# A change to a kernel

A Trainium2 kernel in raw Bass. Each change is traced through the code before it is run; then its result is given, and at the end why.

## The inputs

The reference program's inputs, by name, type and shape:

~~~text
x: float32 [8, 256, 128]
ctx_1024: float32 [8, 256, 128]
g_xattn: float32 [4]
g_ffn: float32 [4]
L0_xattn_Wq: float32 [128, 128]
L0_xattn_bq: float32 [128]
L0_xattn_Wk: float32 [128, 128]
L0_xattn_bk: float32 [128]
L0_xattn_Wv: float32 [128, 128]
L0_xattn_bv: float32 [128]
L0_xattn_Wo: float32 [128, 128]
L0_xattn_bo: float32 [128]
L0_ffn_Wr: float32 [128, 8]
L0_ffn_br: float32 [8]
L0_ffn_W_up: float32 [4, 128, 341]
L0_ffn_b_up: float32 [4, 341]
L0_ffn_W_down: float32 [8, 341, 128]
L0_ffn_b_down: float32 [8, 128]
L1_xattn_ln_gamma: float32 [128]
L1_xattn_ln_beta: float32 [128]
L1_xattn_w_q: float32 [128, 1024]
L1_xattn_w_kv: float32 [128, 2048]
L1_xattn_w_out: float32 [1024, 128]
L1_xattn_b_out: float32 [128]
L1_xattn_gate: float32 [1]
L1_ffn_W_fc: float32 [512, 128]
L1_ffn_ln_w: float32 [512]
L1_ffn_ln_b: float32 [512]
L1_ffn_W_proj: float32 [128, 512]
L2_xattn_Wq: float32 [128, 128]
L2_xattn_Wk: float32 [128, 128]
L2_xattn_Wv: float32 [128, 128]
L2_xattn_Wp: float32 [128, 128]
L2_xattn_bp: float32 [128]
L2_ffn_W1: float32 [8, 128, 512]
L2_ffn_b1: float32 [8, 512]
L2_ffn_W2: float32 [8, 512, 128]
L2_ffn_b2: float32 [8, 128]
L2_ffn_Wr: float32 [128, 8]
L2_ffn_br: float32 [8]
L3_xattn_W_proj: float32 [128, 128]
L3_xattn_b_proj: float32 [128]
L3_ffn_router_w: float32 [128, 8]
L3_ffn_up_w: float32 [8, 128, 512]
L3_ffn_down_w: float32 [8, 512, 128]
~~~

## The kernel

This version passes the check below. Parts that the changes do not touch are left out, as marked.

~~~python
import numpy as np
import concourse.bass as bass
from concourse import mybir
from contextlib import ExitStack
F32 = mybir.dt.float32
F32R = mybir.dt.float32r
BF16 = mybir.dt.bfloat16
I32 = mybir.dt.int32
ALU = mybir.AluOpType
ACT = mybir.ActivationFunctionType
AX = mybir.AxisListType
P = 128
B, S, D = 8, 256, 128
TPB = S // P
NT = B * TPB
H = 16
DH = D // H
HU = H // 2
WINDOW = 64
# ... lines 20 to 25 left out
RING = 4
PROBS = 6
NEG = -1e30
LN_EPS = 1e-5
class Chip:
    def __init__(self, nc, ctx, arrays):
        self.nc, self.ctx, self.a = nc, ctx, arrays
        self.sublayer_sems, self.spent_sems = [], []
        sb = self.sb
# ... lines 35 to 38 left out
        self.ones = sb("ones", [P, P])
# ... lines 40 to 42 left out
        self.banks = [ctx.enter_context(nc.psum_tensor(f"bank{i}", [P, 512], F32)) for i in range(8)]
    def sb(self, name, shape, dt=F32):
        return self.ctx.enter_context(self.nc.sbuf_tensor(name, shape, dt))
# ... lines 46 to 58 left out
def need(eng, sem, value):
    if value > 0:
        eng.wait_ge(sem, value)
def row(v):
    return v.rearrange("(a n) -> a n", a=1)
def col(v):
    return v.rearrange("(n a) -> n a", a=1)
def start_block(c, weights, mask):
# ... lines 67 to 73 left out
    with ExitStack() as own:
        sb = lambda n, s: own.enter_context(nc.sbuf_tensor(n, s, F32))
# ... lines 76 to 80 left out
        with nc.Block() as block:
            @block.sync
            def _(sp):
# ... lines 84 to 87 left out
                for sem, dst, src in weights:
                    sp.dma_start(dst, src).then_inc(sem, 16)
            @block.gpsimd
            def _(g):
                g.memset(c.ones[:], 1.0).then_inc(const, 1)
# ... lines 93 to 95 left out
                g.affine_select(out=c.ident[:], in_=c.ones[:], compare_op=ALU.is_equal, fill=0.0, base=0,
                                pattern=[[-1, P]], channel_multiplier=1).then_inc(const, 1)
                g.wait_ge(const, 4)
                g.tensor_copy(c.identb[:], c.ident[:]).then_inc(const, 1)
                for q in range(NC):
                    part = slice(CH * q, CH * (q + 1))
                    g.wait_ge(stats, 2 * CH * (q + 1))
                    g.tensor_scalar(ve[:, part], mv[:, part, 1], LN_EPS, None, ALU.add).then_inc(rstd_ready, 1)
# ... lines 104 to 115 left out
            def _(v):
# ... lines 117 to 123 left out
                def normalise(q):
# ... lines 125 to 128 left out
                    for t in range(CH * q, CH * (q + 1)):
                        v.tensor_scalar(xn[:, q % 2, t % CH, :], c.x[:, t, :], mv[:, t, 0:1], rstd[:, t:t + 1],
                                        ALU.subtract, ALU.mult).then_inc(xn_ready, 1)
# ... lines 132 to 144 left out
def attention(c, L, w, gate, window=0, rope=False, next_loads=()):
    nc = c.nc
    W = P + window if window else S
    lo = [0, S - W]
    scale = float(1.0 / np.sqrt(DH))
    NPS, TPS, PA, PB, OPB, MISC = c.banks[0:2], c.banks[2:4], c.banks[4], c.banks[5], c.banks[6], c.banks[7]
    U = 2 * B
    SHIFT_ROW = 3 * DH
    stack_loads = lambda u: 16 * (7 * (u // 2 + 1) - min(u // 2 + 1, RING // 2))
    pre = f"L{L}_"
    sem = lambda n: c.sublayer_sem(pre + n)
# ... lines 156 to 168 stand in the diff
        ct = sb("ct", [P, 2, S])
        parts = sb("parts", [P, 4, S], F32R)
        kf = sb("kf", [P, 3, S]) if rope else None
        vt = sb("vt", [P, 2, TPB, D]) if rope else None
        QS = sb("q_stack", [P, RING, HU, S], F32R)
        KS = sb("k_stack", [P, RING, HU, S], F32R)
        q_cleared, k_cleared = sem("q_stack_cleared"), sem("k_stack_cleared")
# ... lines 176 to 182 stand in the diff
        cnT = sb("cnT", [P, S])
        st = sb("st", [P, TPB, 6])
        mv = sb("mv", [P, TPB, 2])
        ve = sb("ve", [P, TPB])
        rstd = sb("rstd", [P, TPB])
        xn = sb("xn", [P, TPB, D])
        with nc.Block() as block:
            @block.sync
            def _(sp):
# ... lines 192 to 195 left out
                def stack(u):
                    b, hf, r = u // 2, u % 2, u % RING
                    sp.wait_ge(split_q, 4 * (b + 1))
                    need(sp, t_ready, (u - RING + 1) * HU)
# ... lines 200 to 202 left out
                    for term, (qp, kp) in enumerate(((0, 2), (1, 2), (0, 3))):
                        for dst, part in ((QS, qp), (KS, kp)):
                            src = parts[hf * 64:hf * 64 + 64, part, :].bitcast(F32)
                            sp.dma_start(dst[DH * term:DH * (term + 1), r, :, :].bitcast(F32),
                                         src).then_inc(stacked[u % 2], 16)
                    if u >= RING:
                        sp.dma_start(QS[SHIFT_ROW:SHIFT_ROW + 2, r, :, :].bitcast(F32),
                                     c.zrow[:].unsqueeze(1).broadcast_to([2, HU, S])).then_inc(stacked[u % 2], 16)
                def shift(u):
                    sp.wait_ge(sh_ready, 2 * (u + 1))
                    sp.wait_ge(n_ready, (u + 1) * HU)
# ... lines 214 to 220 left out
                for t in range(U + 2):
                    if t % 2 == 0 and t // 2 + 2 < B:
                        load_ctx(t // 2 + 2)
                    if t == 0:
                        for s, dst, src in next_loads:
                            sp.dma_start(dst, src).then_inc(s, 16)
# ... lines 227 to 231 left out
            def _(pe):
                def project_qk(b):
                    xs = c.xnT[:, TPB * b:TPB * (b + 1), :].rearrange("p t n -> p (t n)")
# ... lines 235 to 239 left out
                    pe.matmul(PA[:, 0:S], w["WqT"], xs, start=True, stop=True)
# ... lines 241 to 244 left out
                def project_v(b):
                    if rope:
                        pe.wait_ge(k_turned, 2 * b + 2)
# ... lines 248 to 253 left out
                def put_mask(bank):
                    pe.matmul(bank[:, 0:TPB * W], c.identb[:], w["mask"][:].rearrange("p t n -> p (t n)"),
                              start=True, stop=False, skip_group_check=True)
                def scores(u, h):
                    n, r = u * HU + h, u % RING
# ... lines 259 to 261 left out
                    if window:
                        put_mask(NPS[n % 2])
                    for t in range(TPB):
                        m = pe.matmul(NPS[n % 2][:, t * W:(t + 1) * W], QS[:, r, h, t * P:(t + 1) * P],
                                      KS[:, r, h, lo[t]:lo[t] + W], start=not window, stop=True,
                                      skip_group_check=bool(window))
                    m.then_inc(n_ready, 1)
                def scores_t(u, h):
                    n, r = u * HU + h, u % RING
# ... lines 271 to 286 stand in the diff
                        for j in range(4):
# ... lines 288 to 294 stand in the diff
                    pe.wait_ge(max_ready, (u + 1) * HU)
                    pe.wait_ge(va_ready, min(B, (u + 1) // 2 + 1 + (u + 1) % 2))
                    for t in range(TPB):
                        m = pe.transpose(PB[0:HU, t * P:(t + 1) * P], mx[:, u % 2, :, t], c.ident[:])
                    m.then_inc(shT_ready, 1)
                def turn_ctx(u, g):
                    G = 2 * u + g
                    pe.wait_ge(o_ready, G + 1)
                    need(pe, cn_ready, G)
                    for t in range(TPB):
                        m = pe.transpose(MISC[:, t * P:(t + 1) * P], os_[:, G % 2, t * P:(t + 1) * P], c.ident[:])
                    m.then_inc(trT_ready, 1)
                def turn_normed(b):
                    pe.wait_ge(cn_ready, 4 * (b + 1))
                    for t in range(TPB):
                        m = pe.transpose(MISC[:, t * P:(t + 1) * P], cn[:, t, :], c.ident[:])
                    m.then_inc(cnT_ready, 1)
# ... lines 312 to 320 stand in the diff
                    for t in range(TPB):
                        m = pe.transpose(MISC[:, t * P:(t + 1) * P], xn[:, t, :], c.ident[:])
                    m.then_inc(xT_ready, 1)
                for s, all_loads in w["loaded"]:
                    pe.wait_ge(s, all_loads)
                project_qk(0)
                project_v(0)
                for t in range(U + 6):
                    N, T, T3 = t < U, 0 <= t - 2 < U, 0 <= t - 3 < U
                    b4, b5 = (t - 4) // 2, (t - 5) // 2
                    for h in range(HU):
# ... lines 332 to 335 left out
                        if h == 1:
                            if 0 <= t - 1 < U:
# ... lines 338 to 340 left out
                        if h == 2 and t % 2 == 1 and 0 <= b5 < B:
                            pe.wait_ge(cn_ready, min(2 * t - 5, 2 * U))
# ... lines 343 to 347 left out
                        if h == 4 and t % 2 == 0 and 0 <= b4 < B:
                            turn_normed(b4)
                        if h == 5 and T:
                            pv(t - 2, 0)
                        if h == 5 and t % 2 == 0 and t // 2 + 1 < B:
                            project_qk(t // 2 + 1)
                        if h == 6 and t % 2 == 0 and 0 <= b4 < B:
                            out(b4)
                        if h == 7 and t % 2 == 0 and t // 2 + 1 < B:
                            project_v(t // 2 + 1)
                        if h == 7 and T:
                            if t % 2 == 0 and b4 >= 0:
                                pe.wait_ge(resid, b4 + 1)
# ... lines 361 to 364 left out
            def _(act):
# ... lines 366 to 369 left out
                        act.wait_ge(stacked[1], stack_loads(2 * b - 1))
                    act.activation(parts[:, 0, :], PA[:, 0:S], ACT.Identity, bias=w["bq"]).then_inc(split_q, 1)
                def split_k_high(b):
                    if rope:
                        act.wait_ge(kf_ready, b + 1)
                        act.copy(parts[:, 2, :], kf[:, 2, :]).then_inc(split_q, 1)
                    else:
                        act.activation(parts[:, 2, :], PA[:, S:2 * S], ACT.Identity, bias=w["bk"]).then_inc(split_q, 1)
# ... lines 378 to 390 stand in the diff
                    need(act, trT_ready, G - 1)
                    act.copy(os_[:, G % 2, :], OPB[:, 0:S]).then_inc(o_ready, 1)
                def copy_normed(b):
                    act.wait_ge(cnT_ready, b + 1)
                    need(act, po_ready, b)
                    act.copy(cnT[:], MISC[:, 0:S]).then_inc(cnT_copied, 1)
                def copy_ln(b):
                    act.wait_ge(xT_ready, b + 1)
                    act.copy(c.xnT[:, TPB * b:TPB * (b + 1), :].rearrange("p t n -> p (t n)"),
                             MISC[:, 0:S]).then_inc(xnT_ready, 1)
                for s, all_loads in w["loaded"]:
                    act.wait_ge(s, all_loads)
                split_q_high(0)
                split_k_high(0)
                for t in range(U + 6):
                    T, T3 = 0 <= t - 2 < U, 0 <= t - 3 < U
                    b4, b5 = (t - 4) // 2, (t - 5) // 2
                    for h in range(HU):
# ... lines 409 to 412 left out
                        if h == 2 and t % 2 == 1 and 0 <= b5 < B:
                            copy_ln(b5)
                        if h == 4 and t % 2 == 0 and 0 <= b4 < B:
                            copy_normed(b4)
                        if h == 5 and t % 2 == 0 and t // 2 + 1 < B:
                            split_q_high(t // 2 + 1)
                        if h == 6 and t % 2 == 0 and t // 2 + 1 < B:
                            split_k_high(t // 2 + 1)
                        if h == 5 and T:
                            copy_ctx(t - 2, 0)
            @block.gpsimd
            def _(g):
                c.clear_spent(g)
                g.memset(QS[:, 0].bitcast(F32), 0.0).then_inc(q_cleared, 1)
# ... lines 427 to 437 stand in the diff
                def split_low(b):
                    v.wait_ge(proj_q, b + 1)
                    if rope:
                        v.wait_ge(split_q, 4 * b + 1)
                        v.tensor_tensor(kf[:, 0, :], PA[:, S:2 * S], w["cosT"], ALU.mult).then_inc(k_turned, 1)
                        v.tensor_tensor(kf[:, 1, :], PB[:, 0:S], w["sinT"], ALU.mult).then_inc(k_turned, 1)
                        v.wait_ge(k_turned, 2 * b + 2)
                        if b >= 1:
                            v.wait_ge(split_q, 4 * b)
                        v.tensor_tensor(kf[:, 2, :], kf[:, 0, :], kf[:, 1, :], ALU.add).then_inc(kf_ready, 1)
                    v.wait_ge(split_q, 4 * b + 2)
                    v.scalar_tensor_tensor(parts[:, 1, :], PA[:, 0:S], w["bq"], parts[:, 0, :].bitcast(F32),
                                           ALU.add, ALU.subtract).then_inc(split_q, 1)
# ... lines 451 to 454 left out
                    else:
                        v.scalar_tensor_tensor(parts[:, 3, :], PA[:, S:2 * S], w["bk"],
                                               parts[:, 2, :].bitcast(F32), ALU.add, ALU.subtract).then_inc(split_q, 1)
                def place_v(b):
                    v.wait_ge(proj_v, b + 1)
                    if b == 0:
                        v.wait_ge(zeroed, 1)
                    need(v, pv_ready, 4 * (b - 2))
                    dst = va[:, b % 3, :, :, 0:DH]
                    if rope:
                        src = PB[:, :].rearrange("p (s t d) -> p s t d", s=2, t=TPB)
                        for s in range(2):
                            v.tensor_tensor(vt[:, s], src[:, s], w["cs"][:, s], ALU.mult).then_inc(v_turned, 1)
                        v.wait_ge(v_turned, 2 * b + 2)
# ... lines 469 to 472 left out
                    else:
                        for t in range(TPB):
                            if w["bv"] is None:
                                i = v.tensor_copy(dst[:, t], v3(PB[:, 0:S])[:, t])
                            else:
                                i = v.tensor_tensor(dst[:, t], v3(PB[:, 0:S])[:, t],
                                                    w["bv"].rearrange("p (h d) -> p h d", h=H), ALU.add)
                        i.then_inc(va_ready, 1)
                def maxima(u, h):
                    n = u * HU + h
# ... lines 483 to 485 left out
                    v.tensor_reduce(mx[:, u % 2, h, :], NPS[n % 2][:, 0:TPB * W].rearrange("p (t n) -> p t n", t=TPB),
                                    AX.X, ALU.max).then_inc(max_ready, 1)
                def shift(u):
                    v.wait_ge(shT_ready, u + 1)
                    need(v, shifted, 32 * (u - 1))
                    v.tensor_scalar(sh[:, u % 2, 0, :], PB[0:HU, 0:S], -1.0, None, ALU.mult).then_inc(sh_ready, 1)
                    v.wait_ge(sh_ready, 2 * u + 1)
                    v.scalar_tensor_tensor(sh[:, u % 2, 1, :], PB[0:HU, 0:S], -1.0,
                                           sh[:, u % 2, 0, :].bitcast(F32), ALU.mult, ALU.subtract).then_inc(sh_ready, 1)
                def norm_ctx(u, g):
                    G = 2 * u + g
                    v.wait_ge(trT_ready, G + 1)
                    o4 = MISC[:, 0:S].rearrange("p (t j k) -> p t j k", t=TPB, j=4)
                    need(v, cn_ready, G - 1)
                    v.reciprocal(rc[:, G % 2], o4[:, :, :, DH]).then_inc(rc_ready, 1)
                    v.wait_ge(rc_ready, G + 1)
                    if G % 4 == 0:
                        need(v, cnT_ready, G // 4)
                    h0 = 4 * G % H
                    for t in range(TPB):
                        i = v.tensor_tensor(cn[:, t, h0 * DH:(h0 + 4) * DH].rearrange("p (j d) -> p j d", j=4),
                                            o4[:, t, :, 0:DH],
                                            rc[:, G % 2, t, :].rearrange("p (j a) -> p j a", a=1).broadcast_to([P, 4, DH]),
                                            ALU.mult)
# ... lines 510 to 515 stand in the diff
                    for t in range(TPB):
                        v.bn_stats(st[:, t, :], c.x[:, TPB * b + t, :]).then_inc(st_ready, 1)
                    v.wait_ge(st_ready, 2 * (b + 1))
                    for t in range(TPB):
                        v.bn_aggr(mv[:, t, :], st[:, t, :]).then_inc(mv_ready, 1)
                def normalise(b):
                    v.wait_ge(mv_ready, 2 * (b + 1))
                    v.wait_ge(rstd_ready, 2 * (b + 1))
                    need(v, xT_ready, b)
                    for t in range(TPB):
                        v.tensor_scalar(xn[:, t, :], c.x[:, TPB * b + t, :], mv[:, t, 0:1], rstd[:, t:t + 1],
                                        ALU.subtract, ALU.mult).then_inc(xn_ready, 1)
                v.memset(KS[:, 0].bitcast(F32), 1.0).then_inc(k_cleared, 1)
                for s, all_loads in w["loaded"]:
                    v.wait_ge(s, all_loads)
# ... lines 531 to 534 left out
                for t in range(U + 6):
                    N, T, T3 = t < U, 0 <= t - 2 < U, 0 <= t - 3 < U
                    b4, b5 = (t - 4) // 2, (t - 5) // 2
                    for h in range(HU):
                        if h == 0 and t % 2 == 1 and 0 <= b5 < B:
# ... lines 540 to 542 left out
                        if h == 1 and 0 <= t - 1 < U:
# ... lines 544 to 546 left out
                        if h == 6 and t % 2 == 0 and t // 2 + 1 < B:
# ... lines 548 to 556 left out
    sb = lambda n, s, d=F32: own.enter_context(nc.sbuf_tensor(pre + n, s, d))
    return dict(st=sb("st", [P, 4, 6]), mv=sb("mv", [P, 4, 2]), ve=sb("ve", [P, 4]), rstd=sb("rstd", [P, 4]),
                xn=sb("xn", [P, 4, D]))
def ffn(c, L, w, F, tgate, per_group, act_f, rule, double=None, store=None):
# ... lines 561 to 579 left out
    with ExitStack() as own:
        sb = lambda n, s, d=F32: own.enter_context(nc.sbuf_tensor(pre + n, s, d))
# ... lines 582 to 614 left out
        with nc.Block() as block:
            @block.tensor
            def _(pe):
# ... lines 618 to 630 left out
                for s, all_loads in w["loaded"]:
                    pe.wait_ge(s, all_loads)
# ... lines 633 to 706 left out
            def _(act):
                for s, all_loads in w["loaded"]:
                    act.wait_ge(s, all_loads)
# ... lines 710 to 715 left out
                act.activation(pr[:], pr[:], ACT.Exp).then_inc(exp_done, 1)
# ... lines 717 to 735 left out
            def _(g):
# ... lines 737 to 745 left out
                for n in range(NC * rounds):
                    g.wait_ge(mv_ready, 4 * (n + 1))
                    g.tensor_scalar(ve[:], mv[:, :, 1], LN_EPS, None, ALU.add).then_inc(rstd_ready, 1)
# ... lines 749 to 751 left out
            def _(v):
# ... lines 753 to 757 left out
                for s, all_loads in w["loaded"]:
                    v.wait_ge(s, all_loads)
# ... lines 760 to 776 left out
                if rule == "experts":
# ... lines 778 to 810 left out
                    v.tensor_tensor(msk[:], msk[:], pT[:], ALU.mult).then_inc(search_step, 1)
                    v.wait_ge(pe_step, BITS + 4)
                    v.tensor_scalar(gates[:].rearrange("p t e -> p (t e)"), GB[:, 0:P], tgate, None,
                                    ALU.mult).then_inc(gates_ready, 1)
                else:
# ... lines 816 to 830 left out
                    v.tensor_scalar(gates[:], pr[:], tgate, None, ALU.mult).then_inc(gates_ready, 1)
                v.wait_ge(gates_ready, 1)
                def biases(q):
# ... lines 834 to 837 left out
                    xs = c.x[:, CH * q:CH * (q + 1), :].rearrange("p t n -> p (t n)")
                    v.tensor_tensor(xs, LB[:, :], xs, ALU.add).then_inc(bias_added, 1)
                    v.wait_ge(bias_added, q + 1)
                def stats(q, n, src):
                    for t in range(CH):
                        v.bn_stats(st[:, t, :], src(t)).then_inc(st_ready, 1)
# ... lines 844 to 846 left out
                def normalise(q, n, src):
# ... lines 848 to 850 left out
                    for t in range(CH):
                        v.tensor_scalar(xn[:, t, :], src(t), mv[:, t, 0:1], rstd[:, t:t + 1], ALU.subtract,
                                        ALU.mult).then_inc(norm_sem(n), 1)
# ... lines 854 to 871 left out
                for k in range(len(K)):
                    q, g = K[k]
                    for e in range(per_group):
# ... lines 875 to 878 left out
                        for t in range(CH):
                            xt = c.x[:, CH * q + t, :]
                            v.scalar_tensor_tensor(xt, YB[n % 2][:, t * D:(t + 1) * D], gates[:, CH * q + t, x:x + 1],
                                                   xt, ALU.mult, ALU.add).then_inc(added, 1)
# ... lines 883 to 892 left out
def copy_ln(c, act, q, xT_ready, xnT_ready, bank, double):
    act.wait_ge(xT_ready, q + 1)
    dst = c.xnT[:, 4 * q:4 * (q + 1), :].rearrange("p t n -> p (t n)")
    if double:
        act.activation(dst, bank[:, :], ACT.Identity, bias=double[1], scale=double[0]).then_inc(xnT_ready, 1)
    else:
        act.copy(dst, bank[:, :]).then_inc(xnT_ready, 1)
def ternary_ffn(c, w, tgate):
# ... lines 901 to 915 left out
    with ExitStack() as own:
        sb = lambda n, s, d=F32: own.enter_context(nc.sbuf_tensor(pre + n, s, d))
# ... lines 918 to 937 left out
        with nc.Block() as block:
            @block.tensor
            def _(pe):
                for s, all_loads in w["loaded"]:
                    pe.wait_ge(s, all_loads)
                pe.wait_ge(prep, 2)
                pe.matmul(LB[:, 0:2], c.ones[:], sums[:], start=True, stop=True).then_inc(prep_pe, 1)
# ... lines 945 to 997 left out
            def _(act):
                for s, all_loads in w["loaded"]:
                    act.wait_ge(s, all_loads)
# ... lines 1001 to 1026 left out
            def _(g):
# ... lines 1028 to 1033 left out
                for t in range(NT + 15):
                    if t < NT:
                        g.wait_ge(mv_ready, t + 1)
                        need(g, rs_ready, 2 * t)
                        g.tensor_scalar(ve1[:], mv1[:, t % 2, 1:2], LN_EPS, None, ALU.add).then_inc(rs_ready, 1)
                        g.wait_ge(rs_ready, 2 * t + 1)
                        g.tensor_tensor(rs1[:, t % 2], ve1[:], c.mhalf[:, 0:1], ALU.pow).then_inc(rs_ready, 1)
                    if t - 9 >= 0 and (t - 9) % CH == CH - 1 and (t - 9) // CH < NC:
                        q = (t - 9) // CH
                        g.wait_ge(mv2_ready, CH * (q + 1))
                        g.tensor_scalar(ve[:], mv[:, :, 1], LN_EPS, None, ALU.add).then_inc(rs2_ready, 1)
# ... lines 1045 to 1047 left out
            def _(v):
# ... lines 1049 to 1053 left out
                for s, all_loads in w["loaded"]:
                    v.wait_ge(s, all_loads)
# ... lines 1056 to 1073 left out
                for t in range(NT + 15):
# ... lines 1075 to 1081 left out
                    if 0 <= t - 1 < NT:
# ... lines 1083 to 1085 left out
                        v.tensor_scalar(hn[:, n % 2, :], hg[:, n % 2, :], mv1[:, n % 2, 0:1], rs1[:, n % 2, 0:1],
                                        ALU.subtract, ALU.mult).then_inc(hn_ready, 1)
                    if 0 <= t - 2 < NT:
                        low(t - 2)
                    if t - 7 >= 0 and (t - 7) % CH == CH - 1 and (t - 7) // CH < NC:
                        q = (t - 7) // CH
                        v.wait_ge(yT_ready, q + 1)
                        xs = c.x[:, CH * q:CH * (q + 1), :].rearrange("p t n -> p (t n)")
                        v.scalar_tensor_tensor(xs, TB[:, :], tgate, xs, ALU.mult, ALU.add).then_inc(added, 1)
# ... lines 1095 to 1100 left out
                    if t - 10 >= 0 and (t - 10) % CH == CH - 1 and (t - 10) // CH < NC:
# ... lines 1102 to 1105 left out
                        for k in range(CH):
                            v.tensor_scalar(xn[:, k, :], c.x[:, CH * q + k, :], mv[:, k, 0:1], rstd[:, k:k + 1],
                                            ALU.subtract, ALU.mult).then_inc(xn_ready, 1)
def wide_attention(c, w, gate, next_loads):
# ... lines 1110 to 1114 left out
    NPS, TRS, QKB, VB, OB, MISC = c.banks[0:2], c.banks[2:4], c.banks[4], c.banks[5], c.banks[6], c.banks[7]
# ... lines 1116 to 1127 left out
    with ExitStack() as own:
        sb = lambda n, s, d=F32: own.enter_context(nc.sbuf_tensor(pre + n, s, d))
# ... lines 1130 to 1140 left out
        pt = sb("pt", [P, 4, TPB, S])
# ... lines 1142 to 1149 left out
        with nc.Block() as block:
            @block.sync
            def _(sp):
                for b in range(B):
# ... lines 1154 to 1156 left out
                    if b == 1:
                        for s, dst, src in next_loads:
                            sp.dma_start(dst, src).then_inc(s, 16)
            @block.tensor
            def _(pe):
# ... lines 1162 to 1204 left out
                def pv(m):
# ... lines 1206 to 1215 left out
                    i.then_inc(pv_ready, 1)
# ... lines 1217 to 1231 left out
                for s, all_loads in w["loaded"]:
                    pe.wait_ge(s, all_loads)
# ... lines 1234 to 1256 left out
            def _(act):
                def split(m):
                    act.wait_ge(qk_ready, m + 1)
                    need(act, n_ready, 2 * (m - 1))
                    for s in range(2):
                        r = slice(W64 * s, W64 * (s + 1))
                        act.activation(qh[r, m % 2, s, :], QKB[r, 0:S], ACT.Copy, scale=SC).then_inc(hi_ready, 1)
# ... lines 1264 to 1269 left out
                for s, all_loads in w["loaded"]:
                    act.wait_ge(s, all_loads)
# ... lines 1272 to 1285 left out
                act.activation(g2[:], w["gate"], ACT.Tanh).then_inc(gate_ready, 1)
                act.wait_ge(gate_ready, 1)
                act.activation(g2[:], g2[:], ACT.Copy, scale=gate).then_inc(gate_ready, 1)
                act.wait_ge(zeroed, 2)
# ... lines 1290 to 1292 left out
                for m in range(M + 8):
                    b, p = divmod(m, NP)
                    for s in range(2):
# ... lines 1296 to 1298 left out
                        if s == 1 and 0 <= n - 4 < 2 * M:
# ... lines 1300 to 1302 left out
                            act.copy(pt[:, k % 4].rearrange("p t n -> p (t n)"), TRS[k % 2][:, :]).then_inc(pt_odd, 1)
                        if m < M:
                            act.wait_ge(max_ready, n + 1)
                            need(act, tr_ready, n - 3)
                            for t in range(TPB):
                                act.activation(pn[:, n % 4, t, :], NPS[n % 2][:, t * S:(t + 1) * S], ACT.Exp,
                                               bias=nm[:, n % 4, t:t + 1],
                                               accum_out=sm[:, n % 4, t:t + 1]).then_inc(p_ready, 1)
# ... lines 1311 to 1313 left out
                        if s == 0 and 0 <= m - 3 < M:
                            k = m - 3
                            act.wait_ge(pv_ready, k + 1)
# ... lines 1317 to 1323 left out
                    if m >= 15 and (m - 15) % NP == 0 and (m - 15) // NP < B:
                        k = (m - 15) // NP
                        act.wait_ge(xT_ready, k + 1)
                        act.copy(c.xnT[:, TPB * k:TPB * (k + 1), :].rearrange("p t n -> p (t n)"),
                                 MISC[:, 0:S]).then_inc(xnT_ready, 1)
            @block.gpsimd
            def _(g):
# ... lines 1331 to 1340 left out
                g.memset(ql[:].bitcast(F32), 0.0).then_inc(zeroed, 1)
                token_low(0)
                for m in range(M + 8):
                    if m % NP == 2 and m // NP + 1 < B:
                        token_low(m // NP + 1)
                    for s in range(2):
                        n = 2 * m + s
                        if m < M:
                            g.wait_ge(rc_ready, n + 1)
                            g.tensor_scalar(pn[:, n % 4, 0, :], pn[:, n % 4, 0, :], rs[:, n % 4, 0:1], None,
                                            ALU.mult).then_inc(norm0_ready, 1)
                    if m >= 13 and (m - 13) % NP == 0 and (m - 13) // NP < B:
                        k = (m - 13) // NP
                        g.wait_ge(mv_ready, 2 * (k + 1))
                        g.tensor_scalar(ve[:], mv[:, :, 1], LN_EPS, None, ALU.add).then_inc(rstd_ready, 1)
# ... lines 1356 to 1358 left out
            def _(v):
                def split(m):
                    v.wait_ge(hi_ready, 3 * (m + 1))
                    for s in range(2):
                        r = slice(W64 * s, W64 * (s + 1))
                        v.scalar_tensor_tensor(ql[r, m % 2, s, :], QKB[r, 0:S], SC, qh[r, m % 2, s, :].bitcast(F32),
                                               ALU.mult, ALU.subtract).then_inc(lo_ready, 1)
                    v.tensor_tensor(kl[:, m % 2, :], QKB[:, S:2 * S], kh[:, m % 2, :].bitcast(F32),
                                    ALU.subtract).then_inc(lo_ready, 1)
                def recip(n):
                    v.wait_ge(p_ready, 2 * (n + 1))
                    v.reciprocal(rs[:, n % 4, :], sm[:, n % 4, :]).then_inc(rc_ready, 1)
                v.memset(qh[:].bitcast(F32), 0.0).then_inc(zeroed, 1)
                for s, all_loads in w["loaded"]:
                    v.wait_ge(s, all_loads)
# ... lines 1374 to 1381 left out
                v.wait_ge(zeroed, 2)
# ... lines 1383 to 1385 left out
                for m in range(M + 8):
                    for s in range(2):
# ... lines 1388 to 1394 left out
                        if 0 <= n - 1 < 2 * M:
                            k = n - 1
                            v.wait_ge(rc_ready, k + 1)
                            v.tensor_scalar(pn[:, k % 4, 1, :], pn[:, k % 4, 1, :], rs[:, k % 4, 1:2], None,
                                            ALU.mult).then_inc(norm1_ready, 1)
                        if s == 0 and 0 <= n - 4 < 2 * M:
# ... lines 1401 to 1403 left out
                            v.tensor_copy(pt[:, k % 4].rearrange("p t n -> p (t n)"), TRS[k % 2][:, :]).then_inc(pt_even, 1)
                        if s == 0 and m + 1 < M:
                            split(m + 1)
                    if m >= 12 and (m - 12) % NP == 0 and (m - 12) // NP < B:
# ... lines 1408 to 1411 left out
                        xs = c.x[:, TPB * k:TPB * (k + 1), :].rearrange("p t n -> p (t n)")
                        v.scalar_tensor_tensor(xs, MISC[:, 0:S], g2[:, 0:1], xs, ALU.mult, ALU.add).then_inc(resid, 1)
# ... lines 1414 to 1419 left out
                    if m >= 14 and (m - 14) % NP == 0 and (m - 14) // NP < B:
# ... lines 1421 to 1424 left out
                        for t in range(TPB):
                            v.tensor_scalar(xn[:, t, :], c.x[:, TPB * k + t, :], mv[:, t, 0:1], rstd[:, t:t + 1],
                                            ALU.subtract, ALU.mult).then_inc(xn_ready, 1)
def draw_mask(g, mask, window, made):
    W = P + window
    g.memset(mask[:], 0.0).then_inc(made, 1)
    n = 1
    for t in range(TPB):
        off = window * t
        for base, sign in ((window + off, -1), (window - off, 1)):
            g.wait_ge(made, n)
            g.affine_select(out=mask[:, t, :], in_=mask[:, t, :], compare_op=ALU.is_ge, fill=NEG, base=base,
                            pattern=[[sign, W]], channel_multiplier=-sign).then_inc(made, 1)
            n += 1
def program(nc, a, out):
    with ExitStack() as ctx:
# ... lines 1441 to 1445 left out
        class Weights(dict):
# ... lines 1447 to 1449 left out
            def load(self, key, shape, src, place=None, when=at_start):
                self[key] = c.sb(f"{self.name}_{key}", shape, F32)[:] if place is None else place
                self.count += 16
                when.append((self.sem, self[key], src))
                self["loaded"] = [(self.sem, self.count)]
            def load_all(self, prefix, shapes):
                for key, shape in shapes.items():
                    self.load(key, shape, a[prefix + key])
        wide = lambda name: a[name].partition_broadcast(P)
        square = lambda *keys: {k: [P, P] for k in keys}
        mask = c.sb("window_mask", [P, TPB, P + WINDOW], BF16)
        att0 = Weights("att0")
        att0.load_all("L0_", square("WqT", "WkT", "WvT", "WoT"))
# ... lines 1463 to 1469 stand in the diff
        experts0.load("br", [P, E], wide("F0_br"))
        n = E // GROUP0 * FT0 * P
        experts0.load("W1", None, a["F0_W1"], early[:, 0:n])
        experts0.load("W2", None, a["F0_W2"], early[:, n:n + E * FT0 * D])
        experts0.load("b1", [P, E // GROUP0 * FT0], a["F0_b1"])
        experts0.load("b2", [E, D], a["F0_b2"])
        experts0.load_all("", square("same_expert", "earlier_tile"))
        experts0.load("ln", [P, 2], a["L1_ln"])
        att1 = Weights("att1")
        for k, (key, src) in enumerate((("Wq", a["L1_Wq"]), ("Wk", a["L1_Wkv"][:, 0:INNER]),
                                        ("Wv", a["L1_Wkv"][:, INNER:2 * INNER]), ("Wo", a["L1_Wo"]))):
            att1.load(key, None, src, middle[:, k * INNER:(k + 1) * INNER])
        att1.load("bo", [1, D], row(a["L1_bo"]))
        att1.load("gate", [P, 1], wide("L1_gate"))
        ternary = Weights("ternary")
        for k, key in enumerate(("WfT", "WpT")):
            ternary.load(key, None, a["F1_" + key], middle[:, 4 * INNER + k * F:4 * INNER + (k + 1) * F])
# ... lines 1487 to 1493 stand in the diff
        att2["bq"] = 0.0
        experts2, experts3 = Weights("experts2"), Weights("experts3")
        for w, p, place, when in ((experts2, "F2_", middle, after_ternary), (experts3, "F3_", early, after_experts0)):
            w.load("Wr", [P, E], a[p + "Wr"])
            w.load("before", [P, E * E], wide("before"))
            w.load("W1", None, a[p + "W1"], place[:, 0:E * F], when)
            w.load("W2", None, a[p + "W2"], place[:, E * F:2 * E * F], when)
        experts2.load("br", [P, E], wide("F2_br"))
        experts2.load("b1", [P, E * FT], a["F2_b1"])
        experts2.load("b2", [E, D], a["F2_b2"])
# ... lines 1504 to 1510 stand in the diff
        start_block(c, at_start, mask)
        attention(c, 0, att0, gate_att(0), window=WINDOW)
        c.end_sublayer()
        ffn(c, 0, experts0, F0, gate_ffn(0), GROUP0, ACT.Silu, "experts",
            double=(experts0["ln"][:, 0:1], experts0["ln"][:, 1:2]))
        c.end_sublayer()
        wide_attention(c, att1, gate_att(1), after_experts0)
# ... lines 1518 to 1520 left out
        attention(c, 2, att2, gate_att(2), rope=True, next_loads=after_ternary)
# ... lines 1522 to 1524 left out
        attention(c, 3, att3, gate_att(3), window=WINDOW)
        c.end_sublayer()
        ffn(c, 3, experts3, F, gate_ffn(3), 1, ACT.Gelu_apprx_tanh, "four", store=(out, stored))
def feature_first(w):
    return w.reshape(*w.shape[:-1], 2, HU, DH).swapaxes(-1, -2).reshape(w.shape)
def layout(i):
# ... lines 1531 to 1533 left out
    o["ctxT"] = i["ctx_1024"].reshape(B * S, D).T
# ... lines 1535 to 1541 left out
    o["L0_bv"], o["L0_bo"] = i["L0_xattn_bv"], i["L0_xattn_bo"]
# ... lines 1543 to 1596 left out
~~~

## The check

Each version is built for the chip and then run in the instruction-level simulator with its race detector on. The run must end, and the outputs must be finite and agree with the reference within bounds. A version can fail by a data race, a semaphore race, a deadlock, NaN or inf, wrong values, a read of memory that it has not written, or a refusal by the build. The simulator fills memory that was never written with NaN and refuses most reads of bytes that still belong to an earlier tile.

## Change 1, to the kernel above

~~~diff
--- before.py
+++ after.py
@@ -156,13 +156,15 @@
     (ct_in0, ct_in1, proj_q, proj_v, split_q, va_ready, stacked0, stacked1, n_ready, max_ready, shT_ready, sh_ready,
      shifted, t_ready, p_ready, pv_ready, o_ready, trT_ready, rc_ready, cn_ready, cnT_ready, cnT_copied,
      po_ready, resid, st_ready, mv_ready, rstd_ready, xn_ready, xT_ready, xnT_ready, zeroed, kf_ready, k_turned,
-     v_turned) = (
+     v_turned, banded, gated_bias, biased) = (
         sem(n) for n in (
             "ctx_loaded0", "ctx_loaded1", "qk_projected", "v_projected", "qk_split", "v_ready", "stacked0",
             "stacked1", "scores_ready", "max_ready", "maxT_ready", "shift_ready", "shift_stacked",
             "scoresT_ready", "probs_ready", "pv_ready", "ctx_copied", "ctx_turned", "recip_ready", "ctx_normed",
             "ctxT_ready", "ctxT_copied", "out_ready", "resid_ready", "ln_stats", "ln_mv", "ln_rstd", "ln_xn",
-            "ln_xT", "ln_xnT", "zeroed", "k_roped", "k_turned", "v_turned"))
+            "ln_xT", "ln_xnT", "zeroed", "k_roped", "k_turned", "v_turned", "probs_banded", "gated_bias", "biased"))
+    probs_done = banded if window else p_ready
+    PR = 8 if window else PROBS
     ct_in, stacked = [ct_in0, ct_in1], [stacked0, stacked1]
     with ExitStack() as own:
         sb = lambda n, s, d=F32: own.enter_context(nc.sbuf_tensor(pre + n, s, d))
@@ -176,7 +178,7 @@
         va = sb("va", [P, 3, TPB, H, 32])
         mx = sb("mx", [P, 2, HU, TPB])
         sh = sb("sh", [HU, 2, 2, S], F32R)
-        pt = sb("pt", [P, PROBS, TPB, S])
+        pt = sb("pt", [P, PR, TPB, W])
         os_ = sb("os", [P, 2, S])
         rc = sb("rc", [P, 2, TPB, 4])
         cn = sb("cn", [P, TPB, D])
@@ -271,16 +273,13 @@
                     need(pe, p_ready, n - 1)
                     if h == 0:
                         pe.wait_ge(shifted, 32 * (u + 1))
-                    if window:
-                        put_mask(TPS[n % 2])
                     for t in range(TPB):
                         m = pe.matmul(TPS[n % 2][:, t * W:(t + 1) * W], KS[:, r, h, t * P:(t + 1) * P],
-                                      QS[:, r, h, lo[t]:lo[t] + W], start=not window, stop=True,
-                                      skip_group_check=bool(window))
+                                      QS[:, r, h, lo[t]:lo[t] + W], start=True, stop=True)
                     m.then_inc(t_ready, 1)
                 def pv(u, g):
                     G = 2 * u + g
-                    pe.wait_ge(p_ready, 4 * (G + 1))
+                    pe.wait_ge(probs_done, 4 * (G + 1))
                     need(pe, o_ready, G)
                     pe.wait_ge(va_ready, u // 2 + 1)
                     for t in range(TPB):
@@ -288,7 +287,7 @@
                             n = 4 * G + j
                             h = n % H
                             m = pe.matmul(OPB[32 * j:32 * j + 32, lo[t]:lo[t] + W], va[:, u // 2 % 3, t, h, :],
-                                          pt[:, n % PROBS, t, 0:W], start=(t == 0), stop=(t == 1),
+                                          pt[:, n % PR, t, :], start=(t == 0), stop=(t == 1),
                                           skip_group_check=bool(window))
                     m.then_inc(pv_ready, 1)
                 def turn_max(u):
@@ -312,9 +311,8 @@
                 def out(b):
                     pe.wait_ge(cnT_copied, b + 1)
                     for t in range(TPB):
-                        pe.matmul(MISC[:, t * D:(t + 1) * D], cnT[:, t * P:(t + 1) * P], w["WoT"],
-                                  start=True, stop=False)
-                        m = pe.matmul(MISC[:, t * D:(t + 1) * D], c.ones[0:1, :], w["bo"], start=False, stop=True)
+                        m = pe.matmul(MISC[:, t * D:(t + 1) * D], cnT[:, t * P:(t + 1) * P], w["WoT"],
+                                      start=True, stop=True)
                     m.then_inc(po_ready, 1)
                 def turn_ln(b):
                     pe.wait_ge(xn_ready, 2 * (b + 1))
@@ -378,13 +376,9 @@
                 def exps(u, h):
                     n = u * HU + h
                     act.wait_ge(t_ready, n + 1)
-                    need(act, pv_ready, (n - PROBS) // 4 + 1)
-                    src = TPS[n % 2][:, 0:TPB * W]
-                    if window:
-                        src = src.rearrange("p (t n) -> p t n", t=TPB)
-                    else:
-                        src = src.rearrange("p (t n) -> p t n", t=TPB)
-                    act.activation(pt[:, n % PROBS, :, 0:W], src, ACT.Exp, scale=scale).then_inc(p_ready, 1)
+                    need(act, pv_ready, (n - PR) // 4 + 1)
+                    src = TPS[n % 2][:, 0:TPB * W].rearrange("p (t n) -> p t n", t=TPB)
+                    act.activation(pt[:, n % PR, :, :], src, ACT.Exp, scale=scale).then_inc(p_ready, 1)
                 def copy_ctx(u, g):
                     G = 2 * u + g
                     act.wait_ge(pv_ready, G + 1)
@@ -427,11 +421,33 @@
                 g.memset(va[:], 1.0).then_inc(zeroed, 1)
                 for r in range(1, RING):
                     g.memset(QS[:, r].bitcast(F32), 0.0).then_inc(q_cleared, 1)
+                for s, all_loads in w["loaded"]:
+                    g.wait_ge(s, all_loads)
+                g.tensor_scalar(w["bo"], w["bo"], gate, None, ALU.mult).then_inc(gated_bias, 1)
+                g.wait_ge(gated_bias, 1)
                 for b in range(B):
+                    xs = c.x[:, TPB * b:TPB * (b + 1), :]
+                    g.tensor_tensor(xs, xs, w["bo"].rearrange("p (a d) -> p a d", a=1).broadcast_to([P, TPB, D]),
+                                    ALU.add).then_inc(biased, 1)
+                def band(n):
+                    g.wait_ge(p_ready, n + 1)
+                    far, near = pt[:, n % PR, :, WINDOW + 1:W], pt[:, n % PR, :, 0:P - 1]
+                    g.affine_select(out=far, in_=far, compare_op=ALU.is_ge, fill=0.0, base=-1,
+                                    pattern=[[WINDOW, TPB], [-1, P - 1]], channel_multiplier=1)
+                    g.affine_select(out=near, in_=near, compare_op=ALU.is_ge, fill=0.0, base=WINDOW,
+                                    pattern=[[-WINDOW, TPB], [1, P - 1]], channel_multiplier=-1).then_inc(banded, 1)
+                def rstds(b):
                     g.wait_ge(mv_ready, 2 * (b + 1))
                     g.tensor_scalar(ve[:], mv[:, :, 1], LN_EPS, None, ALU.add).then_inc(rstd_ready, 1)
                     g.wait_ge(rstd_ready, 2 * b + 1)
                     g.tensor_tensor(rstd[:], ve[:], c.mhalf[:, 0:TPB], ALU.pow).then_inc(rstd_ready, 1)
+                for t in range(U + 6):
+                    b4 = (t - 4) // 2
+                    for h in range(HU):
+                        if window and 0 <= t - 2 < U:
+                            band((t - 2) * HU + h)
+                        if h == 6 and t % 2 == 0 and 0 <= b4 < B:
+                            rstds(b4)
             @block.vector
             def _(v):
                 v3 = lambda ap: ap.rearrange("p (t h d) -> p t h d", t=TPB, h=H)
@@ -510,6 +526,7 @@
                     i.then_inc(cn_ready, 1)
                 def finish(b):
                     v.wait_ge(po_ready, b + 1)
+                    v.wait_ge(biased, b + 1)
                     xs = c.x[:, TPB * b:TPB * (b + 1), :].rearrange("p t n -> p (t n)")
                     v.scalar_tensor_tensor(xs, MISC[:, 0:S], gate, xs, ALU.mult, ALU.add).then_inc(resid, 1)
                     v.wait_ge(resid, b + 1)
@@ -1463,7 +1480,7 @@
         att0.load("bq", [P, 1], col(a["L0_bq"]))
         att0.load("bk", [P, 1], col(a["L0_bk"]))
         att0.load("bv", [P, D], wide("L0_bv"))
-        att0.load("bo", [1, D], row(a["L0_bo"]))
+        att0.load("bo", [P, D], wide("L0_bo"))
         att0["mask"] = mask
         experts0 = Weights("experts0")
         experts0.load("Wr", [P, E], a["F0_Wr"])
@@ -1487,7 +1504,7 @@
         ternary.load_all("F1_", {"lnw": [P, FT], "lnb": [P, FT]})
         att2 = Weights("att2")
         att2.load_all("L2_", square("WqT", "WkT", "WkTs", "WoT", "WvT", "WvTs"))
-        att2.load("bo", [1, D], row(a["L2_bo"]))
+        att2.load("bo", [P, D], wide("L2_bo"))
         att2.load("cosT", [P, S], a["rope_cosT"])
         att2.load("sinT", [P, S], a["rope_sinT"])
         att2.load("cs", [P, 2, TPB, D], a["rope_cs"])
@@ -1504,7 +1521,7 @@
         experts3.update(br=None, b1=None, b2=None)
         att3 = Weights("att3")
         att3.load_all("L3_", square("WqT", "WvT", "WoT"))
-        att3.load("bo", [1, D], row(a["L3_bo"]))
+        att3.load("bo", [P, D], wide("L3_bo"))
         att3.update(WkT=att3["WqT"], bq=0.0, bk=0.0, bv=None, mask=mask)
         gate_att = lambda layer: c.gates_t[:, layer:layer + 1]
         gate_ffn = lambda layer: c.gates_t[:, 4 + layer:5 + layer]
~~~

### Trace

**Step 1. Inventory.**
- Names: three new semaphores, `banded`, `gated_bias` and `biased`. `probs_done` is `banded` in windowed layers, else `p_ready`. `PR` is 8 or 6.
- `pt`: from [P, 6, 2, 256] to [P, PR, 2, W].
- `scores_t`: loses `put_mask` on TPS; both matmuls use `start=True, stop=True`.
- `pv`: waits on `probs_done` and reads `pt[:, n % PR, t, :]`.
- `out`: loses the rank-one `bo` matmul; one matmul per t into MISC.
- `exps`: slot modulus and `pv_ready` need use PR.
- Pool queue: waits for the loads, scales `w["bo"]` by gate, adds it to all of `c.x`, then runs `band(n)` and `rstds(b)`.
- `finish`: waits `biased >= b + 1`.
- `bo`: loaded as [P, D] by broadcast in layers 0, 2 and 3.

**Step 2. Space.** Windowed `pt` is 8·2·192·4 = 12288 bytes per partition. The old one was 6·2·256·4 = 12288. Rope has W = 256 and PR = 6, so 12288 again. `bo` at [1, D] already reserved 512 bytes on every partition, the same as [P, D]. Nothing grows.

**Step 3. Are the band predicates right?** W = 192, lo = [0, 64]. `draw_mask` keeps column n where 64 + 64t − n + p ≥ 0 and 64 − 64t + n − p ≥ 0.
- `far` starts at column 65, with j = n − 65. It keeps −1 + 64t − j + p ≥ 0, so n ≤ 64 + 64t + p. Columns up to 64 always satisfy this.
- `near` has j = n and keeps 64 − 64t + n − p ≥ 0. Columns from 127 satisfy it at t = 1, p = 127 exactly, with 0.

The window is symmetric in query and key, so the transposed scores take the same mask. Both patterns match the view shape [2, 127].

**Step 4. Does dropping the TPS mask break accumulation or overflow?** The two matmuls write columns 0:192 and 192:384 of one bank. The second `start` clears bits but leaves data, and no later matmul accumulates there. Shift rows still come from masked NPS maxima, so a score outside the band may exceed the shift. The exponent is scaled by 0.25, and the value is replaced by fill 0.0. Overflow would need a score some 350 above the maximum, which nothing printed suggests.

**Step 5. Slot reuse in `exps`.** n = 7: (−1)//4 + 1 = 0, no wait. n = 8 overwrites slot 0: waits `pv_ready` 1, and group 0 read n = 0..3. n = 12: waits 2, group 1 read n = 4..7. n = 127: (119)//4 + 1 = 30, group 29 covers n = 116..119. Each `pv` waited on `banded`, so Pool's in-place work on the slot is also finished. This reuse is covered.

**Step 6. Inside `band`.** The first instruction is `g.affine_select(out=far, in_=far, ...)`, with no increment. The next is `g.affine_select(out=near, in_=near, ...).then_inc(banded, 1)`. No wait stands between them. Do their bytes overlap? `far` is columns 65..191 and `near` is 0..126, so columns 65..126 of both t are shared: 62 columns each. For n = 0 the first writes `pt[:, 0, :, 65:127]` and the second reads and rewrites those bytes. This is a read after write and a write after write on one engine.

What could order them? `g.wait_ge(p_ready, n + 1)` precedes both and speaks only of ScalarE. `banded` rises after the second. The Trainium skill's GPSIMD reference says a completion gates whatever waits on the instruction's semaphore and does not hold back the next Pool instruction; consecutive Pool instructions are not a barrier between cores. Here each core touches its own 16 partitions, and that page has a core begin N+1 only after its share of N, so silicon may well give right bytes. It names stale reads only across cores. The simulator's detector is a separate matter: the instructions are joined by no semaphore. Elsewhere Pool dependences with identical partitions carry one: `g.wait_ge(rstd_ready, 2 * b + 1)` between the write and read of `ve`, `g.wait_ge(rs_ready, 2 * t + 1)`, `g.wait_ge(made, n)` between in-place selects of `mask`, and the new `g.wait_ge(gated_bias, 1)`. The band pair alone lacks it, in all 128 trips of layer 0.

**Step 7. Does `banded` cover the first select for the PE?** Pool is strict FIFO and each core does the first share before the second, so the second's completion implies the first's. The suspicion adds nothing beyond step 6.

**Step 8. Bias path.** `w["bo"]` is scaled after the `loaded` waits; readers follow `gated_bias` 1. The eight additions touch disjoint pairs of `c.x` tiles and give `biased` 1..8. `finish(0)` waits 1, `finish(7)` waits 8. Statistics follow `resid`, so no printed reader precedes the bias. The arithmetic x + gate·bo + gate·(cn·Wo) equals the old result. All operands are SBUF, legal for Pool, and the broadcast is only an input.

**Step 9. Can Pool's order deadlock?** At t = 4 Pool runs bands 16..22, then `rstds(0)`, which needs `mv_ready` 2, before band 23. PE at t = 4 runs `pv(2, 0)` at h = 5, needing `banded` 20, which is 16..19 and already met; then `out(0)` at h = 6. `finish(0)` and its statistics need only that output and `biased`. A printed PE wait on `resid` at h = 7 needs no band 23. The VectorE call site of `finish` is left out, so no cycle can be shown; the last trip, t = 20, has U = 16 and T false, so no band is outstanding. In the rope layer `band` is skipped and `probs_done` is `p_ready`.

**Step 10. Weighing.** Space, predicates, slot counts and bias all hold. What stands is the pair in `band`, overlapping on 62 columns per t with nothing between. It is met in layer 0 at the first band, on every schedule. The doubt is whether the detector credits Pool's order on equal partitions. The forecast is a reported data race on `pt` between the two selects.

Verdict before the run: it fails with a data race (chance of passing: 29 in 100).

### Result

The version failed with a data race.

~~~text
RaceCondition: Single-core race (core 0)
READ(L0_pt) without proper synchronization with prior op WRITE(L0_pt) which is Pool instruction #38, but this READ is only synchronized with Pool instructions through #29.
Prior Instruction I-2692 :  PL TensorScalarAffineSelect wait:S[L0_probs_ready]>=1 out=[dt.float32@L0_pt_set+65:[[3072, 128], [192, 2], [1, 127]]] in=[R[Pool_zero], dt.float32@L0_pt_set+65:[[3072, 128], [192, 2], [1, 127]]] base=-1 pattern=[[64, 2], [-1, 127]] channel_multiplier=1 compare_op=AluOpType.is_ge fill_value=nan 
Current Instruction I-2693 :  PL TensorScalarAffineSelect out=[dt.float32@L0_pt_set:[[3072, 128], [192, 2], [1, 127]]] in=[R[Pool_zero], dt.float32@L0_pt_set:[[3072, 128], [192, 2], [1, 127]]] base=64 pattern=[[-64, 2], [1, 127]] channel_multiplier=-1 compare_op=AluOpType.is_ge fill_value=nan  update:S[L0_probs_banded]++1
~~~

## Trying a fix

Step 6 found it. Instruction I-2692 is the `far` select of `band(0)`, at `L0_pt` offset 65; I-2693 is `near`, at offset 0. Pool #38 is the former, and the latter is synchronized only through #29. A semaphore wait must join them.

~~~diff
--- before.py
+++ after.py
@@ -280,5 +280,5 @@
                 def pv(u, g):
                     G = 2 * u + g
-                    pe.wait_ge(probs_done, 4 * (G + 1))
+                    pe.wait_ge(probs_done, (8 if window else 4) * (G + 1))
                     need(pe, o_ready, G)
                     pe.wait_ge(va_ready, u // 2 + 1)
@@ -434,5 +434,6 @@
                     far, near = pt[:, n % PR, :, WINDOW + 1:W], pt[:, n % PR, :, 0:P - 1]
                     g.affine_select(out=far, in_=far, compare_op=ALU.is_ge, fill=0.0, base=-1,
-                                    pattern=[[WINDOW, TPB], [-1, P - 1]], channel_multiplier=1)
+                                    pattern=[[WINDOW, TPB], [-1, P - 1]], channel_multiplier=1).then_inc(banded, 1)
+                    g.wait_ge(banded, 2 * n + 1)
                     g.affine_select(out=near, in_=near, compare_op=ALU.is_ge, fill=0.0, base=WINDOW,
                                     pattern=[[-WINDOW, TPB], [1, P - 1]], channel_multiplier=-1).then_inc(banded, 1)
~~~

Band n now raises `banded` to 2n + 1 before `near` and to 2n + 2 after it. Group G ends with n = 4G + 3, so 8(G + 1) matches; the rope layer keeps 4(G + 1). No tile or semaphore is added. What remains is a fault hidden behind this race, perhaps in the new Pool order around `rstds` or in unmasked scores, which seems less likely than a pass. Chance of passing: 82 in 100.

The patched version passed the check.

The pass confirms that the race between the two selects was the fault and that the doubled counts agree; it was not run on a chip. The patch cures it and gives up any overlap of `near` with `far` of one band. "A semaphore wait must join them" is too strong: per-t views, 65..191 and 0..62 at t = 0, 129..191 and 0..126 at t = 1, would share no column (untested).

## Why change 1 failed

For the check, a Pool read of bytes that an earlier Pool instruction wrote needs a wait, direct or through another engine, or an explicit drain, that places it after that write's completion, even though both are on the Pool queue. The rule comes from the detector's message and the code's habit. Before the change, `put_mask(TPS[n % 2])` applied the window in PSUM, so Pool edited no `pt` slot.

On a chip: both views cover 128 partitions from the same start, so one core serves the same partitions in both. The Trainium skill's GPSIMD reference describes stale reads across different cores and says a core starts its next share after finishing its own. Whether the core's own writes have landed by then is unsettled (not run).

The trace in hindsight. The forecast was right, and step 6 decided it. Steps 4 and 9 hold false statements. Step 4 says "The exponent is scaled by 0.25" and "some 350 above the maximum"; `DH = D // H` is 8, so the scale is 1/sqrt(8), about 0.354, and an fp32 overflow near 88 needs about 250. The patched version's pass shows finite, agreeing outputs. Step 9 calls t = 20 the last trip, but `range(U + 6)` ends at t = 21, and the last `rstds` call is at t = 18; T is false from t = 18 on, so its point that no band is outstanding stands. Step 7 rests on a guess that a core's first writes are complete when its second share completes. Step 9 also leans on left-out call sites; the patched version's pass shows no deadlock with the same Pool loop. The result settles step 10's doubt: the detector gave no credit for Pool queue order, even on equal partitions.

To carry over. When a Pool instruction reads bytes that an earlier Pool instruction wrote, look for a wait, direct or through another engine, or an explicit drain, that places the read after the write's completion. For an in-place edit split into two instructions, intersect their column ranges first.
